# Token mixing, top-8 mixture-of-experts with capacity, then routed low-rank adapter head

A Trainium2 kernel in Tile, and a series of changes to it. Each change is traced through the code, then its result is given.

The first loop takes 32 blocks of 128 tokens. It mixes each block by matmul, stores it to `hbuf`, picks eight of 64 experts per token, and writes running counts and weights per expert to `ranks`, while `carried` copies `x` into `ybuf`. The expert loop finds each expert's 256 slots by looking up `ranks`, gathers their rows from `hbuf`, runs gate, up and down products with seven block products in place of eight, and scatters the results into `ybuf`. The last phase reads `ybuf` two blocks at a time and applies a head with routed low-rank adapters. The wrappers `pe`, `act`, `dve`, `pool` and `sync` keep instructions in code order, and tracked dependencies between tiles supply the semaphores between engines.

## The inputs

The reference program's inputs, by name, type and shape:

~~~text
x: float32 [32, 128, 1024]
itok_B_1_198: int32 [32]
itok_B_0_6: int32 [32]
L0_cond_weights: float32 [200, 128, 128]
L0_ffn_gate_w: float32 [64, 1024]
L0_ffn_wg: float32 [64, 1024, 384]
L0_ffn_wu: float32 [64, 1024, 384]
L0_ffn_wd: float32 [64, 384, 1024]
L1_cond_W: float32 [1024, 1024]
L1_cond_A: float32 [8, 16, 1024]
L1_cond_Bm: float32 [8, 1024, 16]
L1_cond_scalings: float32 [8]
L1_ffn_base_w: float32 [1024, 1024]
L1_ffn_base_b: float32 [1024]
L1_ffn_router_w: float32 [8, 1024]
L1_ffn_router_b: float32 [8]
L1_ffn_lora_A: float32 [8, 1024, 16]
L1_ffn_lora_B: float32 [8, 16, 1024]
~~~

## The kernel

This version passes the check below. Parts that the changes do not touch are left out, as marked.

~~~python
from contextlib import ExitStack
import concourse.bass as bass
import concourse.tile as tile
from concourse import mybir
from concourse.masks import make_identity
from concourse._compat import with_exitstack
F32 = mybir.dt.float32
I32 = mybir.dt.int32
U32 = mybir.dt.uint32
AF = mybir.ActivationFunctionType
ALU = mybir.AluOpType
AX = mybir.AxisListType
PSUM = bass.MemoryType.PSUM
DRAM = bass.MemoryType.DRAM
P = 128
NB = 32
NT = NB * P
H = 1024
HC = H // P
E = 64
K = 8
I = 384
IC = I // P
CAP = 256
NJ = CAP // P
LOW = -3.0e38
LORA_SCALING = 2.0
E2 = 8
R = 16
GB = 4
NX = E2 * R + E2
NO = H + NX
BLOCKS = [(0, 388), (388, 776), (776, NO)]
PIECES = [(0, 126), (126, 320), (320, 512)]
BW = 388
NS = BLOCKS[1][1]
NA = NX + R
HH = HC // 2
KC = HC + 2
NQP = NB // 2
Q = 32
NQ = P // Q
# ... lines 43 to 64 left out
):
    nc = tc.nc
    dram = ctx.enter_context(tc.tile_pool(name="dram", bufs=1, space=DRAM))
    const = ctx.enter_context(tc.tile_pool(name="const", bufs=1))
    comb = ctx.enter_context(tc.tile_pool(name="comb", bufs=1))
    hbuf = dram.tile([NT + P, H], F32, name="hbuf")
    ybuf = dram.tile([NT + P, H], F32, name="ybuf")
    ranks = dram.tile([E, NB + 1, 2, P], F32, name="ranks")
    cwbuf = dram.tile([P, HC, NS], F32, name="cwbuf")
    ident = const.tile([P, P], F32, name="ident")
    make_identity(nc, ident)
    ones = const.tile([P, P], F32, name="ones")
    nc.gpsimd.memset(ones, 1.0)
    pcol = const.tile([P, 1], F32, name="pcol")
# ... lines 79 to 81 left out
    iota_t = const.tile([P, P], F32, name="iota_t")
    nc.gpsimd.iota(
        iota_t, pattern=[[1, P]], base=0, channel_multiplier=0, allow_small_or_imprecise_dtypes=True
    )
    row0 = const.tile([P, E], F32, name="row0")
    nc.gpsimd.iota(
        row0,
        pattern=[[NB + 1, E]],
        base=0,
        channel_multiplier=0,
        allow_small_or_imprecise_dtypes=True,
    )
    slotc = const.tile([P, NJ], F32, name="slotc")
    nc.gpsimd.iota(
        slotc,
        pattern=[[P, NJ]],
        base=0,
        channel_multiplier=1,
        allow_small_or_imprecise_dtypes=True,
    )
    quad = const.tile([P, 1], F32, name="quad")
    over = const.tile([P, NQ - 1], F32, name="over")
    for q in range(1, NQ):
        nc.vector.tensor_scalar(over[:, q - 1 : q], pcol, float(q * Q), None, ALU.is_ge)
    nc.vector.tensor_reduce(quad, over, AX.X, ALU.add)
    inquad = const.tile([P, 1], F32, name="inquad")
    nc.vector.tensor_scalar(inquad, quad, -float(Q), pcol, ALU.mult, ALU.add)
    mytok = const.tile([P, 1], F32, name="mytok")
    nc.vector.tensor_scalar(mytok, inquad, float(NQ), quad, ALU.mult, ALU.add)
    upon = const.tile([P, P], F32, name="upon")
    nc.vector.tensor_scalar(upon, iota_t, mytok, None, ALU.is_ge)
    order = const.tile([P, P], F32, name="order")
    nc.vector.tensor_scalar(order, iota_t, mytok, None, ALU.is_equal)
    qrow = const.tile([P, 1], F32, name="qrow")
    nc.vector.tensor_scalar(qrow, quad, float(P), None, ALU.mult)
    qmask = const.tile([P, NQ], F32, name="qmask")
    nc.vector.tensor_scalar(qmask, iota_t[:, 0:NQ], quad, None, ALU.is_equal)
    spread = const.tile([P, P], F32, name="spread")
    nc.gpsimd.iota(
        spread,
        pattern=[[0, NQ], [1, Q]],
        base=0,
        channel_multiplier=0,
        allow_small_or_imprecise_dtypes=True,
    )
    nc.vector.tensor_scalar(spread, spread, inquad, None, ALU.is_equal)
    cond_i = const.tile([P, NB], I32, name="cond_i")
    nc.sync.dma_start(cond_i, cond.to_broadcast([P, NB]))
    cond_rows = const.tile([P, NB], I32, name="cond_rows")
    nc.vector.tensor_scalar(cond_rows, cond_i, float(P), pcol, ALU.mult, ALU.add)
    adapter_i = const.tile([P, NB], I32, name="adapter_i")
    scal_bc = const.tile([P, E2], F32, name="scal_bc")
    adapter_rows = const.tile([P, NB], I32, name="adapter_rows")
    adapter_f = const.tile([P, NB], F32, name="adapter_f")
    smask = const.tile([P, NB, E2], F32, name="smask")
    own = const.tile([P, HC], F32, name="own")
    far = const.tile([P, 1], F32, name="far")
    rb_bc = const.tile([P, E2], F32, name="rb_bc")
    G_sb = comb.tile([P, NO], F32, name="G_sb")
    wpool = ctx.enter_context(ExitStack())
    wts = wpool.enter_context(tc.tile_pool(name="wts", bufs=2, side="right"))
    fpool = ctx.enter_context(ExitStack())
    fs = fpool.enter_context(tc.tile_pool(name="fs", bufs=1))
    pf = fpool.enter_context(tc.tile_pool(name="pf", bufs=1, space=PSUM))
    slot_tok = fs.tile([P, E * NJ], I32, name="slot_tok")
    slot_w = fs.tile([P, E * NJ], F32, name="slot_w")
    slot_row = fs.tile([P, E * NJ * NQ], I32, name="slot_row")
    upto = fs.tile([P, E, NB], F32, name="upto")
    def head_block(n):
        lo, hi = BLOCKS[n]
        hw = wts.tile([P, HC * BW], F32, name=f"hw_{n}", tag="wg")
        hw = hw[:, 0 : HC * (hi - lo)].rearrange("p (j o) -> p j o", j=HC)
        sync.dma_start(hw, head_w[:, lo:hi].rearrange("(j p) o -> p j o", p=P))
        return hw
    def left_block(u, k, tag):
        wb = wts.tile([P, 3, HC, P], F32, name=f"WB_{u}_{k}", tag=tag)
        sync.dma_start(wb, WB[:, 3 * k : 3 * k + 3, :, :])
        return [wb[:, d, :, :] for d in range(3)]
    def multiplied(n, d, hw, left, pool, tag, pe):
        w = BLOCKS[n][1] - BLOCKS[n][0]
        pcw = pool.tile([P, 512], F32, name=f"pcw_{n}_{d}", tag=tag)[:, 0:w]
        for j in range(HC):
            if j == HC // 2:
                yield
            pe.matmul(pcw, left[d][:, j, :], hw[:, j, :], start=(j == 0), stop=(j == HC - 1))
        yield pcw
    def kept(ins):
        tc.keep_in_program_order(ins)
        return ins
    class InOrder:
        def __init__(self, engine):
            self.engine = engine
        def __getattr__(self, name):
            op = getattr(self.engine, name)
            return lambda *args, **kw: kept(op(*args, **kw))
# ... lines 177 to 179 left out
    def looked_up(es):
        n = len(es)
        u = es[0]
        some = upto[:, u : u + n, :]
        batch = fs.tile([P, n, NJ], F32, name=f"batch_{u}", tag="batch", bufs=3)
        rank = fs.tile([P, n, NJ], F32, name=f"rank_{u}", tag="rank", bufs=3)
        for j in range(NJ):
            past = fs.tile([P, n, NB], F32, name=f"past_{u}_{j}", tag="past")
            dve.tensor_scalar(past, some, slotc[:, j : j + 1], None, ALU.is_le)
            dve.tensor_reduce(batch[:, :, j], past, AX.X, ALU.add)
            dve.tensor_tensor(past, past, some, ALU.mult)
            dve.tensor_reduce(rank[:, :, j], past, AX.X, ALU.max)
            dve.tensor_scalar(
                rank[:, :, j], rank[:, :, j], -1.0, slotc[:, j : j + 1], ALU.mult, ALU.add
            )
        row = fs.tile([P, n, NJ], I32, name=f"row_{u}", tag="row", bufs=3)
        dve.tensor_tensor(
            row, batch, row0[:, u : u + n].unsqueeze(2).to_broadcast([P, n, NJ]), ALU.add
        )
        return {"u": u, "n": n, "batch": batch, "rank": rank, "row": row, "rk": None, "got": 0}
    def fetched(some, count):
        if some["rk"] is None:
            some["rk"] = fs.tile(
                [P, some["n"] * NJ, 2, P], F32, name=f"rkg_{some['u']}", tag="rkg"
            )
        for s in range(some["got"], some["got"] + count):
            kept(
                nc.gpsimd.indirect_dma_start(
                    out=some["rk"][:, s, :, :].rearrange("p i t -> p (i t)"),
                    out_offset=None,
                    in_=ranks.rearrange("e b i t -> (e b) (i t)"),
                    in_offset=bass.IndirectOffsetOnAxis(
                        ap=some["row"][:, s // NJ, s % NJ : s % NJ + 1], axis=0
                    ),
                )
            )
        some["got"] += count
    def found(some, lo, hi):
        u = some["u"] + lo
        n = (hi - lo) * NJ
        flat = some["batch"][:, lo:hi, :].rearrange("p e j -> p (e j)")
        rank = some["rank"][:, lo:hi, :].rearrange("p e j -> p (e j)")
        rk = some["rk"][:, lo * NJ : hi * NJ, :, :]
        hit = fs.tile([P, n, P], F32, name=f"hit_{u}", tag="hit")
        place = fs.tile([P, n], F32, name=f"place_{u}", tag="place")
        dve.tensor_tensor(
            hit, rk[:, :, 0, :], rank.unsqueeze(2).to_broadcast([P, n, P]), ALU.is_le
        )
        dve.tensor_reduce(place, hit, AX.X, ALU.add)
        yield
        dve.tensor_tensor(
            hit,
            iota_t.unsqueeze(1).to_broadcast([P, n, P]),
            place.unsqueeze(2).to_broadcast([P, n, P]),
            ALU.is_equal,
        )
        dve.tensor_tensor(hit, hit, rk[:, :, 1, :], ALU.mult)
        yield
        mine = slice(u * NJ, u * NJ + n)
        dve.tensor_reduce(slot_w[:, mine], hit, AX.X, ALU.add)
        empty = fs.tile([P, n], F32, name=f"empty_{u}", tag="empty")
        dve.tensor_scalar(empty, flat, float(NB), pcol, ALU.is_equal, ALU.mult)
        dve.tensor_tensor(place, place, empty, ALU.add)
        tok = fs.tile([P, n], F32, name=f"tok_{u}", tag="tok")
        dve.scalar_tensor_tensor(tok, flat, float(P), place, ALU.mult, ALU.add)
        quarter = fs.tile([P, n], F32, name=f"quarter_{u}", tag="quarter")
        dve.scalar_tensor_tensor(quarter, flat, float(NQ * P), place, ALU.mult, ALU.add)
        byq = fs.tile([P, n, NQ], F32, name=f"byq_{u}", tag="byq")
        dve.tensor_tensor(
            byq,
            quarter.unsqueeze(2).to_broadcast([P, n, NQ]),
            qmask.unsqueeze(1).to_broadcast([P, n, NQ]),
            ALU.mult,
        )
        dve.tensor_copy(slot_tok[:, mine], tok)
        some["byq"] = (u, n, byq)
    def rows_spread(some):
        u, n, byq = some["byq"]
        prow = pf.tile([P, 512], F32, name=f"prow_{u}", tag="prow")[:, 0 : n * NQ]
        pe.matmul(
            prow, spread, byq.rearrange("p s q -> p (s q)"), start=True, stop=True
        )
        some["prow"] = (slice(u * NJ * NQ, (u * NJ + n) * NQ), prow)
    def found_at_once(some, lo, hi):
        for _ in found(some, lo, hi):
            pass
    def placed(some):
        rows, prow = some["prow"]
        dve.tensor_scalar(slot_row[:, rows], prow, qrow, None, ALU.add)
    quarters = hbuf.rearrange("n (a w) -> (n a) w", a=NQ)
    def gathered(e):
        halves = []
        for j in range(NJ):
            xin = fs.tile([P, NQ, W4], F32, name=f"xin_{e}_{j}", tag="xin", bufs=4)
            for q in range(NQ):
                s = (e * NJ + j) * NQ + q
                kept(
                    nc.gpsimd.indirect_dma_start(
                        out=xin[:, q, :],
                        out_offset=None,
                        in_=quarters,
                        in_offset=bass.IndirectOffsetOnAxis(
                            ap=slot_row[:, s : s + 1], axis=0
                        ),
                    )
                )
            halves.append(xin)
        return halves
    ppool = ExitStack()
    pa_big = ppool.enter_context(tc.tile_pool(name="pa_big", bufs=4, space=PSUM))
    pa_sm = ppool.enter_context(tc.tile_pool(name="pa_sm", bufs=3, space=PSUM))
    with (
        tc.tile_pool(name="a1", bufs=1) as a1,
        tc.tile_pool(name="a6", bufs=6) as a6,
        tc.tile_pool(name="a2", bufs=2) as a2,
    ):
        xs, ws, hTs, hqs, plogs, tops, lefts_of, exs, masks, wts_of = ({} for _ in range(10))
        def loaded_batch(b):
            ws[b] = a6.tile([P, P], F32, name=f"w_{b}", tag="w_b")
            pool.indirect_dma_start(
                out=ws[b],
                out_offset=None,
                in_=cond_w,
                in_offset=bass.IndirectOffsetOnAxis(ap=cond_rows[:, b : b + 1], axis=0),
            )
            xs[b] = a6.tile([P, HC, P], F32, name=f"x_{b}", tag="x_q")
            queue = pool if 2 <= b < 6 else sync
            queue.dma_start(xs[b].rearrange("p j c -> p (j c)"), x_q[b])
        def carried(b):
            sync.dma_start(ybuf[b * P : (b + 1) * P, :], x[b])
        def mixed(b):
            hT = a2.tile([P, HC, P], F32, name=f"hT_{b}", tag="hT", bufs=4)
            x_b, w_b = xs.pop(b), ws.pop(b)
            for n in range(2):
                ph = pa_big.tile([P, HH, P], F32, name=f"ph_{b}_{n}", tag="big")
                for j in range(HH):
                    pe.matmul(ph[:, j, :], x_b[:, n * HH + j, :], w_b, start=True, stop=True)
                act.copy(hT[:, n * HH : (n + 1) * HH, :], ph)
            hTs[b] = hT
        def as_rows(b):
            hqs[b] = a2.tile([P, NQ, HC, Q], F32, name=f"hq_{b}", tag="hq", bufs=3)
            dve.transpose(
                hqs[b].rearrange("p b j c -> p j b c"),
                hTs[b].rearrange("p j (b i) -> p j b i", i=Q),
            )
        def stored(b):
            act.dma_start(
                hbuf[b * P : (b + 1) * P, :], hqs.pop(b).rearrange("p b j c -> p (b j c)")
            )
        def logits(b):
            g, t = divmod(b, GB)
            if t == 0:
                plogs[g] = pa_sm.tile([P, GB, E], F32, name=f"plog_{g}", tag="sm")
            hT = hTs[b]
            for j in range(HC):
                pe.matmul(
                    plogs[g][:, t, :],
                    hT[:, j, :],
# ... lines 338 to 341 left out
        def topped(b):
            g, t = divmod(b, GB)
            if t == 0:
                tops[g] = a2.tile([P, GB, K], F32, name=f"top_{g}", tag="top")
                lefts_of[g] = a2.tile([P, GB, E], F32, name=f"left_{g}", tag="left")
            dve.max(tops[g][:, t, :], plogs[g][:, t, :])
            dve.match_replace(lefts_of[g][:, t, :], tops[g][:, t, :], plogs[g][:, t, :], LOW)
            if t == GB - 1:
                nmax = a2.tile([P, GB], F32, name=f"nmax_{g}", tag="nmax")
                dve.tensor_scalar(nmax, tops[g][:, :, 0], -1.0, None, ALU.mult)
                masks[g] = a2.tile([P, GB, E], F32, name=f"mask_{g}", tag="mask")
                dve.tensor_scalar(masks[g], lefts_of[g], LOW, None, ALU.is_equal)
                exs[g] = nmax
        def powers(g):
            nmax = exs[g]
            exs[g] = a2.tile([P, GB, E], F32, name=f"ex_{g}", tag="ex")
            for t in range(GB):
                act.activation(
                    exs[g][:, t, :], plogs[g][:, t, :], AF.Exp, bias=nmax[:, t : t + 1]
                )
        def weights_of(g):
            wt = a2.tile([P, GB, E], F32, name=f"wt_{g}", tag="wt")
            dve.tensor_tensor(wt, exs[g], masks[g], ALU.mult)
            wsum = a2.tile([P, GB], F32, name=f"wsum_{g}", tag="wsum")
            dve.tensor_reduce(wsum, wt, AX.X, ALU.add)
            rsum = a2.tile([P, GB], F32, name=f"rsum_{g}", tag="rsum")
            dve.reciprocal(rsum, wsum)
            dve.tensor_tensor(wt, wt, rsum.unsqueeze(2).to_broadcast([P, GB, E]), ALU.mult)
            wts_of[g] = wt
        def counted(g):
            mask, wt = masks[g], wts_of[g]
            pcnt = pf.tile([P, 512], F32, name=f"pcnt_{g}", tag="prow")
            pcnt = pcnt[:, 0 : GB * E].rearrange("p (t e) -> p t e", t=GB)
            pe.matmul(pcnt, ones, mask, start=True, stop=True)
            for t in range(GB):
                b = g * GB + t
                if b == 0:
                    dve.tensor_copy(upto[:, :, b], pcnt[:, t, :])
                else:
                    dve.tensor_tensor(upto[:, :, b], upto[:, :, b - 1], pcnt[:, t, :], ALU.add)
            for i in range(2):
                rk_sb = a2.tile([E, 2, 2, P], F32, name=f"rk_{g}_{i}", tag="rk")
                prk = pa_sm.tile([E, 2, 2, P], F32, name=f"prk_{g}_{i}", tag="sm")
                for t in range(2):
                    pe.matmul(prk[:, t, 0, :], mask[:, 2 * i + t, :], upon, start=True, stop=True)
                    pe.matmul(prk[:, t, 1, :], wt[:, 2 * i + t, :], order, start=True, stop=True)
                act.copy(rk_sb, prk)
                two = slice(g * GB + 2 * i, g * GB + 2 * i + 2)
                act.dma_start(ranks[:, two, :, :], rk_sb)
        def combined(n, d):
            lo, hi = BLOCKS[n]
            halves = multiplied(n, d, hws[n], lefts, pa_big, "big", pe)
            next(halves)
            yield
            pcw = next(halves)
            if d < HC:
                cw = fs.tile([P, BW], F32, name=f"cw_{n}_{d}", tag="cw", bufs=3)[:, 0 : hi - lo]
                act.copy(cw, pcw)
                act.dma_start(cwbuf[:, d, lo:hi], cw)
            else:
                act.copy(G_sb[:, lo:hi], pcw)
            yield
        loaded_batch(0)
        gw_sb = a1.tile([P, HC, E], F32, name="gw_sb")
        sync.dma_start(gw_sb.rearrange("p j e -> p (j e)"), gate_w)
        for b in range(1, 6):
            loaded_batch(b)
        zeros = a1.tile([P, 256], F32, name="zeros")
        dve.memset(zeros, 0.0)
        pad = a1.tile([E, 2, P], F32, name="pad")
        dve.memset(pad[:, 0, :], float(NT))
        dve.memset(pad[:, 1, :], 0.0)
        rest = [(0, d) for d in range(HC + 1)]
        copies = iter(range(NB))
        def some_rows():
            for _ in combined(*rest.pop(0)):
                pass
        for b in range(NB):
# ... lines 420 to 428 left out
            if t == 0 and g >= 0:
                powers(g)
                weights_of(g)
            elif t == 1 and g >= 0:
                counted(g)
            if b + 6 < NB:
# ... lines 435 to 442 left out
            if b == 22:
                hws[1] = head_block(1)
            if b >= 10:
                carried(next(copies))
            if b in (8, 11, 14, 17, 20, 23, 26):
                some_rows()
            if b == 25:
                for buf in (hbuf, ybuf):
                    pool.dma_start(
                        buf[NT : NT + P, :].rearrange("p (n c) -> p n c", c=256),
                        zeros.unsqueeze(1).to_broadcast([P, H // 256, 256]),
                    )
                pool.dma_start(ranks[:, NB, :, :], pad)
# ... lines 456 to 467 left out
        counted(NB // GB - 1)
    part = {0: looked_up([0, 1, 2, 3])}
    fetched(part[0], 2 * NJ)
    nc.sync.dma_start(adapter_i, adapter.to_broadcast([P, NB]))
    nc.sync.dma_start(scal_bc, scal.to_broadcast([P, E2]))
    nc.sync.dma_start(rb_bc, router_b.to_broadcast([P, E2]))
    def batch_needs():
        dve.tensor_scalar(adapter_rows, adapter_i, float(P), pcol, ALU.mult, ALU.add)
        dve.tensor_copy(adapter_f, adapter_i)
        dve.tensor_tensor(
            smask,
            adapter_f.unsqueeze(2).to_broadcast([P, NB, E2]),
            iota_t[:, 0:E2].unsqueeze(1).to_broadcast([P, NB, E2]),
            ALU.is_equal,
        )
        dve.tensor_tensor(
            smask, smask, scal_bc.unsqueeze(1).to_broadcast([P, NB, E2]), ALU.mult
        )
        dve.tensor_scalar(own, iota_t[:, 0:HC], float(Q), inquad, ALU.mult, ALU.add)
        dve.tensor_scalar(far, quad, float(W4), None, ALU.mult)
        dve.tensor_scalar(own, own, far, None, ALU.add)
    with (
        tc.tile_pool(name="b1", bufs=1, reuse_waits="tile") as b1,
        tc.tile_pool(name="b2", bufs=2, reuse_waits="tile") as b2,
        ExitStack() as bpool,
    ):
        def columns(e, halves):
            xT = b2.tile([P, HC, CAP], F32, name=f"xT_{e}", tag="xT")
            for j in range(NJ):
                dve.transpose(
                    xT[:, :, j * P : (j + 1) * P].rearrange("p j (q r) -> p q j r", r=Q),
                    halves[j].rearrange("p q (j c) -> p q j c", c=Q),
                )
            return xT
        def loaded(e):
            wg_sb = wts.tile([P, HC * BW], F32, name=f"wg_{e}", tag="wg")
            queue = sync if e == 0 else nc.sync
            queue.dma_start(wg_sb[:, 0 : HC * I], wg[e])
            wg_sb = wg_sb[:, 0 : HC * I].rearrange("p (j i) -> p j i", j=HC)
            wu_sb = wts.tile([P, HC, I], F32, name=f"wu_{e}", tag="wu")
            queue.dma_start(wu_sb.rearrange("p j i -> p (j i)"), wu[e])
            if e == 0:
                for b in copies:
                    carried(b)
            wd_sb = wts.tile([P, IC, H], F32, name=f"wd_{e}", tag="wd")
            queue.dma_start(wd_sb.rearrange("p i h -> p (i h)"), wd[e])
            return wg_sb, wu_sb, wd_sb
        def weight_sums(e, wg_sb, wu_sb, right):
            b11, b21 = wg_sb[:, 0:HH, :], wg_sb[:, HH:HC, :]
            b12, b22 = wu_sb[:, 0:HH, :], wu_sb[:, HH:HC, :]
            t1, t2, t4 = (
                b1.tile([P, HH, I], F32, name=f"t{k}_{e}", tag=f"t{k}") for k in (1, 2, 4)
            )
            right.update({1: b11, 2: b21, 3: b22, 4: t4, 5: t1, 6: t2, 7: b12})
            yield dve.tensor_tensor(t1, b12, b11, ALU.subtract)
            yield dve.tensor_tensor(b12, b22, b12, ALU.subtract)
            yield dve.tensor_tensor(t2, b22, t1, ALU.subtract)
            yield dve.tensor_tensor(t4, b21, t2, ALU.subtract)
        def token_sums(e, xT, left):
            a11, a12 = xT[:, 0:HH, 0:P], xT[:, HH:HC, 0:P]
            a21, a22 = xT[:, 0:HH, P:CAP], xT[:, HH:HC, P:CAP]
            s1, s2, s4 = (
                b1.tile([P, HH, P], F32, name=f"s{k}_{e}", tag=f"s{k}") for k in (1, 2, 4)
            )
            left.update({1: a11, 2: a12, 3: s4, 4: a22, 5: s1, 6: s2, 7: a21})
            yield dve.tensor_tensor(s1, a21, a22, ALU.add)
            yield dve.tensor_tensor(a21, a11, a21, ALU.subtract)
            yield dve.tensor_tensor(s2, s1, a11, ALU.subtract)
            yield dve.tensor_tensor(s4, a12, s2, ALU.subtract)
        def product(into, k, left, right, js=range(HH), start=False, stop=False):
            for j in js:
                pe.matmul(
                    into,
                    left[k][:, j, :],
                    right[k][:, j, :],
                    start=(start and j == 0),
                    stop=(stop and j == HH - 1),
                    skip_group_check=True,
                )
        def bank(e, tag, width, bufs=1):
            return pb.tile([P, 512], F32, name=f"p{tag}_{e}", tag=tag, bufs=bufs)[:, 0:width]
        def kept_copy(e, name, src, width=I):
            out = b1.tile([P, width], F32, name=f"{name}_{e}", tag=name)
            act.copy(out, src)
            return out
        def sigmoid(e, name, gate):
            h = b1.tile([P, I], F32, name=f"{name}_{e}", tag=name)
            act.activation(h, gate, AF.Sigmoid)
            return h
        def added(one, other):
            dve.tensor_tensor(one, one, other, ALU.add)
            return one
        def weighed(e, j, h, up):
            s = e * NJ + j
            dve.scalar_tensor_tensor(h, h, slot_w[:, s : s + 1], up, ALU.mult, ALU.mult)
        def gated(e, x, p1, left, right, tokens, weights, downs):
            v = bank(e, "v", I)
            product(v, 5, left, right, start=True)
            p5 = kept_copy(e, "p5", v)
            late = e == 0
            for _ in range(0 if late else 2):
                next(weights, None)
            for _ in downs:
                pass
            product(x, 6, left, right)
            u2 = kept_copy(e, "u2", x)
            y = bank(e, "y", I)
            product(y, 2, left, right, start=True, stop=True)
            gate1 = added(p1, y)
            product(x, 7, left, right)
            u3 = kept_copy(e, "u3", x)
            h1 = sigmoid(e, "h1", gate1)
            next(tokens, None)
            if e == 0:
                rows_spread(part[0])
                placed(part[0])
            dve.tensor_tensor(h1, h1, gate1, ALU.mult)
            up2 = added(u3, p5)
            product(v, 3, left, right, stop=True)
            up1 = added(u2, v)
            weighed(e, 0, h1, up1)
            searched(e)
            product(x, 4, left, right, stop=True)
            h2 = sigmoid(e, "h2", x)
            gate2 = kept_copy(e, "gate2", x)
            dve.tensor_tensor(h2, h2, gate2, ALU.mult)
            weighed(e, 1, h2, up2)
            next(tokens, None)
            next(tokens, None)
            for _ in range(3 if late else 0 if e in find or e in look else 1):
                next(weights, None)
            return h1, h2
        def turned(e, j, h):
            pt = pb.tile([P, 4, P], F32, name=f"pth_{e}_{j}", tag="pth")
            for i in range(IC):
                pe.transpose(pt[:, i, :], h[:, i * P : (i + 1) * P], ident)
            hT = b1.tile([P, IC + j, P], F32, name=f"hT{j}_{e}", tag=f"hT{j}")
            act.copy(hT[:, 0:IC, :], pt[:, 0:IC, :])
            return hT
        def down_sums(e, wd_sb, right):
            b11, b12 = wd_sb[:, 0, 0:512], wd_sb[:, 0, 512:H]
            b21, b22 = wd_sb[:, 1, 0:512], wd_sb[:, 1, 512:H]
            t1, t2, t4 = (
                b1.tile([P, 512], F32, name=f"td{k}_{e}", tag=f"td{k}") for k in (1, 2, 4)
            )
            right.update({1: b11, 2: b21, 3: b22, 4: t4, 5: t1, 6: t2, 7: b12})
            yield dve.tensor_tensor(t1, b12, b11, ALU.subtract)
            yield dve.tensor_tensor(t2, b22, t1, ALU.subtract)
            yield dve.tensor_tensor(b12, b22, b12, ALU.subtract)
            yield dve.tensor_tensor(t4, b21, t2, ALU.subtract)
        def down(e, h, wd_sb, right, following, tokens, weights):
            def term(into, left, cols, start=False, stop=False):
                pe.matmul(into, left, cols, start=start, stop=stop, skip_group_check=True)
# ... lines 621 to 636 left out
            s1, s2, s4 = (
                b1.tile([P, P], F32, name=f"sd{k}_{e}", tag=f"sd{k}") for k in (1, 2, 4)
# ... lines 639 to 650 left out
            o = [b2.tile([P, H], F32, name=f"o_{e}_{j}", tag=f"o{j}", bufs=1) for j in range(NJ)]
            y = bank(f"{e}d", "y", 512)
            term(y, hT0[:, 1, :], right[2], start=True)
            v = bank(f"{e}d", "v", 512)
            term(v, hT1[:, 2, :], third[1], start=True)
            term(x, s2, right[6])
            u2 = kept_copy(e, "u2d", x, 512)
            term(v, s1, right[5])
            p5 = kept_copy(e, "p5d", v, 512)
            term(y, hT0[:, 2, :], third[0], stop=True)
            term(x, hT1[:, 0, :], right[7])
            u3 = kept_copy(e, "u3d", x, 512)
            dve.tensor_tensor(o[0][:, 0:512], p1, y, ALU.add)
            term(v, s4, right[3])
            term(v, hT1[:, 3, :], third[1], stop=True)
            dve.tensor_tensor(o[1][:, 512:H], u3, p5, ALU.add)
            term(x, hT1[:, 1, :], right[4])
            term(x, hT1[:, 2, :], third[0], stop=True)
            dve.tensor_tensor(o[0][:, 512:H], u2, v, ALU.add)
            act.copy(o[1][:, 0:512], x)
            return x1, q1, o
        fetch, find, place, look = {}, {}, {}, {}
# ... lines 673 to 679 left out
            if k > 1:
                look[max(4 * k - 10, 0)] = k
        search = {}
        def searched(e):
            for k in find.get(e, ()):
                if k not in search:
                    search[k] = found(part[k], 0, 4)
                next(search[k], None)
            if e in look:
                part[look[e]] = looked_up(list(range(4 * look[e], 4 * look[e] + 4)))
        mine = loaded(0)
        left, right = {}, {}
        for d in range(HC + 1):
            step = combined(1, d)
            next(step)
            if d == 1:
                batch_needs()
            elif d == 2:
                found_at_once(part[0], 0, 1)
                rows_spread(part[0])
                placed(part[0])
                xin = gathered(0)
            elif d == 3:
                fetched(part[0], 2 * NJ)
                found_at_once(part[0], 1, 2)
                rows_spread(part[0])
                for _ in weight_sums(0, *mine[:2], right):
                    pass
                placed(part[0])
                halves = gathered(1)
                xT = columns(0, xin)
                for _ in token_sums(0, xT, left):
                    pass
            next(step)
        ppool.close()
        pb = bpool.enter_context(tc.tile_pool(name="pb", bufs=1, space=PSUM, reuse_waits="tile"))
        x1 = bank(0, "x", I, bufs=3)
        product(x1, 1, left, right, start=True)
        p1 = kept_copy(0, "p1", x1)
        found_at_once(part[0], 2, 4)
        part[1] = looked_up([4, 5, 6, 7])
        fetched(part[1], 4 * NJ)
        for e in range(E):
            wd_sb = mine[2]
            following = ({}, {})
            tokens = weights = iter(())
            if e + 1 < E:
                mine = loaded(e + 1)
                xT = columns(e + 1, halves)
                tokens = token_sums(e + 1, xT, following[0])
                weights = weight_sums(e + 1, *mine[:2], following[1])
            if 0 < e < E - 2:
                halves = gathered(e + 2)
            downs = {}
            h = gated(e, x1, p1, left, right, tokens, weights, down_sums(e, wd_sb, downs))
            if e == 0:
                halves = gathered(e + 2)
            left, right = following
            x1, p1, o = down(e, h, wd_sb, downs, following if e + 1 < E else None, tokens, weights)
            for j in range(NJ):
                s = e * NJ + j
                kept(
                    nc.gpsimd.indirect_dma_start(
                        out=ybuf,
                        out_offset=bass.IndirectOffsetOnAxis(ap=slot_tok[:, s : s + 1], axis=0),
                        in_=o[j],
# ... lines 746 to 749 left out
                if j == 0:
                    for k, count in fetch.get(e, ()):
                        fetched(part[k], count)
    fpool.close()
    c1 = ctx.enter_context(tc.tile_pool(name="c1", bufs=1, reuse_waits="tile"))
    c2 = ctx.enter_context(tc.tile_pool(name="c2", bufs=2, reuse_waits="tile"))
    pc_p = ctx.enter_context(tc.tile_pool(name="pc_p", bufs=4, space=PSUM, reuse_waits="tile"))
    pc_x = ctx.enter_context(tc.tile_pool(name="pc_x", bufs=1, space=PSUM, reuse_waits="tile"))
    pc_t = ctx.enter_context(tc.tile_pool(name="pc_t", bufs=2, space=PSUM, reuse_waits="tile"))
    X0 = c1.tile([P, KC, 2 * P], F32, name="X_0", tag="X")
    chan = c1.tile([P, 2, 512], F32, name="chan")
    BM = c1.tile([P, KC, 2, 512], F32, name="BM")
    pxw = [c1.tile([P, HC, NA], F32, name=f"pxw_{i}") for i in range(2)]
    step = c1.tile([P, HC], F32, name="step")
# ... lines 764 to 770 left out
    t1, t2, t4 = (c1.tile([P, KC // 2, 512], F32, name=f"ts{k}") for k in (1, 2, 4))
    def rows_of(k):
        return BM.rearrange("p (c k) n w -> p k c n w", k=2)[:, k]
    def map_sums(lo, hi):
        b11, b12 = rows_of(0)[:, :, 0, lo:hi], rows_of(0)[:, :, 1, lo:hi]
        b21, b22 = rows_of(1)[:, :, 0, lo:hi], rows_of(1)[:, :, 1, lo:hi]
        yield dve.tensor_tensor(t1[:, :, lo:hi], b12, b11, ALU.subtract)
        dve.tensor_tensor(t2[:, :, lo:hi], b22, t1[:, :, lo:hi], ALU.subtract)
        dve.tensor_tensor(b12, b22, b12, ALU.subtract)
        yield dve.tensor_tensor(t4[:, :, lo:hi], b21, t2[:, :, lo:hi], ALU.subtract)
# ... lines 781 to 789 left out
    def with_ones(d, lo, hi, src):
        dve.scalar_tensor_tensor(
            BM[:, d, :, lo:hi], chan[:, :, lo:hi], own[:, d : d + 1], src, ALU.is_equal, ALU.add
        )
    def loaded_x1(q, side):
        rows = ybuf[q * 2 * P : (q + 1) * 2 * P, :]
        xq = side.tile([P, 2 * NQ, W4], F32, name=f"xq_{q}", tag="xq", bufs=1)
        for a in range(NQ):
            nc.sync.dma_start(
                xq[a * Q : (a + 1) * Q, :, :],
                rows[:, a * W4 : (a + 1) * W4].rearrange("(q r) w -> r q w", r=Q),
            )
        return xq
    def own_maps(q):
        ab = c2.tile([P, 2, HC * R], F32, name=f"ab_{q}", tag="ab")
        for t in range(2):
            b = 2 * q + t
            pool.indirect_dma_start(
                out=ab[:, t, :],
                out_offset=None,
                in_=AT,
                in_offset=bass.IndirectOffsetOnAxis(ap=adapter_rows[:, b : b + 1], axis=0),
            )
        return ab
    def turned_x1(q, xq, side):
        X = X0 if q == 0 else side.tile([P, KC, 2 * P], F32, name=f"X_{q}", tag="X", bufs=1)
        for t in range(2):
            dve.transpose(
                X[:, 0:HC, t * P : (t + 1) * P].rearrange("p j (q r) -> p q j r", r=Q),
                xq[:, t * NQ : (t + 1) * NQ, :].rearrange("p q (j c) -> p q j c", c=Q),
            )
        return X
    def inner(q, X, ab):
        px = pc_x.tile([P, 2, NA], F32, name=f"px_{q}", tag="px")
# ... lines 824 to 835 left out
        pxs = c2.tile([P, 2, NX], F32, name=f"pxs_{q}", tag="pxs")
        act.copy(pxs, px[:, :, 0:NX])
        xm = c2.tile([P, 2, E2, R], F32, name=f"xm_{q}", tag="xm")
# ... lines 839 to 845 left out
    def turned_in(q, X, chunk, m):
        pt = pc_t.tile([P, 2, P], F32, name=f"pt_{q}_{chunk}", tag="pt")
        for t in range(2):
            pe.transpose(pt[:, t, :], m[:, t].rearrange("p e r -> p (e r)"), ident)
        act.copy(X[:, chunk, :], pt.rearrange("p t c -> p (t c)"))
    def corrected(q, X, pxs):
        pg = pc_x.tile([P, 2, NX], F32, name=f"pg_{q}", tag="pg")
        for t in range(2):
            pe.matmul(
                pg[:, t, :],
                X[:, HC + 1, t * P : (t + 1) * P],
                G_sb[:, 0:NX],
                start=True,
                stop=True,
            )
        return pg
    def routed(q, pxs, pg):
        dve.tensor_tensor(pxs, pxs, pg, ALU.add)
        lg = c2.tile([P, 2, E2], F32, name=f"lg_{q}", tag="lg")
# ... lines 865 to 867 left out
        nmax = c2.tile([P, 2], F32, name=f"nmaxc_{q}", tag="nmaxc")
        dve.tensor_reduce(nmax, lg, AX.X, ALU.max, negate=True)
        ex = c2.tile([P, 2, E2], F32, name=f"exc_{q}", tag="exc")
        top = c2.tile([P, 2, 8], F32, name=f"topc_{q}", tag="topc")
        idx = c2.tile([P, 2, 8], U32, name=f"idxc_{q}", tag="idxc")
# ... lines 873 to 877 left out
        idxf = c2.tile([P, 2, 2], F32, name=f"idxfc_{q}", tag="idxfc")
        dve.tensor_copy(idxf, idx[:, :, 0:2])
        tsum = c2.tile([P, 2], F32, name=f"tsumc_{q}", tag="tsumc")
        dve.tensor_reduce(tsum, top[:, :, 0:2], AX.X, ALU.add)
        rtop = c2.tile([P, 2], F32, name=f"rtopc_{q}", tag="rtopc")
        dve.reciprocal(rtop, tsum)
        gv = c2.tile([P, 2, 2], F32, name=f"gv_{q}", tag="gv")
# ... lines 885 to 892 left out
        pick = c2.tile([P, 2, 2, E2], F32, name=f"pick_{q}", tag="pick")
# ... lines 894 to 903 left out
        gate = c2.tile([P, 2, E2], F32, name=f"gate_{q}", tag="gate")
        dve.tensor_tensor(gate, pick[:, :, 0, :], pick[:, :, 1, :], ALU.add)
        mid = c2.tile([P, 2, E2, R], F32, name=f"mid_{q}", tag="mid")
# ... lines 907 to 913 left out
    def token_sums2(q, X):
        A = X.rearrange("p (c k) t -> p k c t", k=2)
        a11, a12 = A[:, 0, :, 0:P], A[:, 1, :, 0:P]
        a21, a22 = A[:, 0, :, P : 2 * P], A[:, 1, :, P : 2 * P]
        s1, s2, s4 = (
            c1.tile([P, KC // 2, P], F32, name=f"ss{k}_{q}", tag=f"ss{k}") for k in (1, 2, 4)
        )
        dve.tensor_tensor(s1, a21, a22, ALU.add)
        dve.tensor_tensor(s2, s1, a11, ALU.subtract)
        dve.tensor_tensor(a21, a11, a21, ALU.subtract)
        dve.tensor_tensor(s4, a12, s2, ALU.subtract)
        return {1: a11, 2: a12, 3: s4, 4: a22, 5: s1, 6: s2, 7: a21}
# ... lines 926 to 951 left out
    for d in range(HC + 1):
# ... lines 953 to 958 left out
        if d == 3:
            X = turned_x1(0, xq, c1)
# ... lines 961 to 974 left out
    c3 = ctx.enter_context(tc.tile_pool(name="c3", bufs=1, side="right", reuse_waits="tile"))
    bias = c3.tile([P, 2, 512], F32, name="bias")
# ... lines 977 to 979 left out
    for q in range(NQP):
# ... lines 981 to 983 left out
        def product2(k):
            bank = pc_p.tile([P, 512], F32, name=f"pr_{u}_{k}", tag="pp")
            for c in range(KC // 2):
                pe.matmul(
                    bank, left[k][:, c, :], right[k][:, c, :], start=(c == 0), stop=(c == KC // 2 - 1)
                )
            return bank
        def summed(name, one, other, out=None):
            if out is None:
                out = c3.tile([P, 512], F32, name=f"{name}_{u}", tag=name)
            dve.tensor_tensor(out, one, other, ALU.add)
            return out
        o = [c3.tile([P, H], F32, name=f"out{t}_{u}", tag=f"out{t}", bufs=2) for t in range(2)]
        rows = [slice((2 * q + t) * P, (2 * q + t + 1) * P) for t in range(2)]
        if more:
            X = turned_x1(q + 1, xq, side)
# ... lines 1000 to 1044 left out
):
# ... lines 1046 to 1055 left out
    def by_quarter(v):
        return v.reshape(NQ, HC, Q, -1).transpose(0, 2, 1, 3).reshape(P, HC, -1)
# ... lines 1058 to 1084 left out
    for name, v in ins.items():
        v = np.ascontiguousarray(v)
        arrays[f"in_{name}"] = v
        args.append(
            nc.dram_tensor(
# ... lines 1090 to 1092 left out
    args.append(nc.dram_tensor("out_y", (NT, H), F32, kind="ExternalOutput").ap())
# ... lines 1094 to 1098 left out
~~~

## The check

Each version is built for the chip and then run in the instruction-level simulator with its race detector on. The run must end, and the outputs must be finite and agree with the reference within bounds. A version can fail by a data race (a PSUM bank conflict among them), a semaphore race, a deadlock, NaN or inf, wrong values, a read of memory that it has not written, or a refusal by the build. The simulator fills memory that was never written with NaN and refuses most reads of bytes that still belong to an earlier tile. Tile gives a tile its slot at its first write; tiles of one tag take their slots in the order in which the code first writes them, while other ready work may be reordered; a deadlock over slots is found when the kernel is built.

## Change 1, to the kernel above

This one passes the check and is taken as given; some later changes start from it.

~~~diff
--- before.py
+++ after.py
@@ -501,7 +501,7 @@
             return xT
         def loaded(e):
             wg_sb = wts.tile([P, HC * BW], F32, name=f"wg_{e}", tag="wg")
-            queue = sync if e == 0 else nc.sync
+            queue = act if e == 0 else nc.sync
             queue.dma_start(wg_sb[:, 0 : HC * I], wg[e])
             wg_sb = wg_sb[:, 0 : HC * I].rearrange("p (j i) -> p j i", j=HC)
             wu_sb = wts.tile([P, HC, I], F32, name=f"wu_{e}", tag="wu")
~~~

## Change 2, on top of change 1

~~~diff
--- before.py
+++ after.py
@@ -305,8 +305,8 @@
             xs[b] = a6.tile([P, HC, P], F32, name=f"x_{b}", tag="x_q")
             queue = pool if 2 <= b < 6 else sync
             queue.dma_start(xs[b].rearrange("p j c -> p (j c)"), x_q[b])
-        def carried(b):
-            sync.dma_start(ybuf[b * P : (b + 1) * P, :], x[b])
+        def carried(b, queue):
+            queue.dma_start(ybuf[b * P : (b + 1) * P, :], x[b])
         def mixed(b):
             hT = a2.tile([P, HC, P], F32, name=f"hT_{b}", tag="hT", bufs=4)
             x_b, w_b = xs.pop(b), ws.pop(b)
@@ -443,7 +443,7 @@
             if b == 22:
                 hws[1] = head_block(1)
             if b >= 10:
-                carried(next(copies))
+                carried(next(copies), sync)
             if b in (8, 11, 14, 17, 20, 23, 26):
                 some_rows()
             if b == 25:
@@ -507,8 +507,7 @@
             wu_sb = wts.tile([P, HC, I], F32, name=f"wu_{e}", tag="wu")
             queue.dma_start(wu_sb.rearrange("p j i -> p (j i)"), wu[e])
             if e == 0:
-                for b in copies:
-                    carried(b)
+                queue = sync
             wd_sb = wts.tile([P, IC, H], F32, name=f"wd_{e}", tag="wd")
             queue.dma_start(wd_sb.rearrange("p i h -> p (i h)"), wd[e])
             return wg_sb, wu_sb, wd_sb
@@ -569,6 +568,9 @@
                 next(weights, None)
             for _ in downs:
                 pass
+            if e == 0:
+                placed(part[0])
+                stepped(e)
             product(x, 6, left, right)
             u2 = kept_copy(e, "u2", x)
             y = bank(e, "y", I)
@@ -578,9 +580,6 @@
             u3 = kept_copy(e, "u3", x)
             h1 = sigmoid(e, "h1", gate1)
             next(tokens, None)
-            if e == 0:
-                rows_spread(part[0])
-                placed(part[0])
             dve.tensor_tensor(h1, h1, gate1, ALU.mult)
             up2 = added(u3, p5)
             product(v, 3, left, right, stop=True)
@@ -680,11 +679,14 @@
             if k > 1:
                 look[max(4 * k - 10, 0)] = k
         search = {}
-        def searched(e):
+        def stepped(e):
             for k in find.get(e, ()):
                 if k not in search:
                     search[k] = found(part[k], 0, 4)
                 next(search[k], None)
+        def searched(e):
+            if e > 0:
+                stepped(e)
             if e in look:
                 part[look[e]] = looked_up(list(range(4 * look[e], 4 * look[e] + 4)))
         mine = loaded(0)
@@ -696,27 +698,32 @@
                 batch_needs()
             elif d == 2:
                 found_at_once(part[0], 0, 1)
+            elif d == 3:
+                found_at_once(part[0], 1, 2)
+            next(step)
+            if d in (2, 3):
                 rows_spread(part[0])
                 placed(part[0])
+            if d == 2:
                 xin = gathered(0)
+                fetched(part[0], 2 * NJ)
             elif d == 3:
-                fetched(part[0], 2 * NJ)
-                found_at_once(part[0], 1, 2)
-                rows_spread(part[0])
+                halves = gathered(1)
                 for _ in weight_sums(0, *mine[:2], right):
                     pass
-                placed(part[0])
-                halves = gathered(1)
                 xT = columns(0, xin)
                 for _ in token_sums(0, xT, left):
                     pass
-            next(step)
+            if d > 1:
+                for b in [b for b, _ in zip(copies, range(2))]:
+                    carried(b, act)
         ppool.close()
         pb = bpool.enter_context(tc.tile_pool(name="pb", bufs=1, space=PSUM, reuse_waits="tile"))
         x1 = bank(0, "x", I, bufs=3)
         product(x1, 1, left, right, start=True)
         p1 = kept_copy(0, "p1", x1)
         found_at_once(part[0], 2, 4)
+        rows_spread(part[0])
         part[1] = looked_up([4, 5, 6, 7])
         fetched(part[1], 4 * NJ)
         for e in range(E):
~~~

The remaining `ybuf` copies move to `act`, two per step from `d` of 2, expert 0's `wd_sb` load returns to `sync`, and the placing and searching of slots are reordered. Two things are to be checked: whether `slot_row` holds an expert's rows before `gathered` reads them, and whether every block number left in `copies` reaches `carried`.

In the step for `d` of 2, `found_at_once(part[0], 0, 1)` makes `byq` for expert 0. `rows_spread` multiplies it into `prow`, and `placed` writes columns 0 to 7 of `slot_row`. `gathered(0)` reads s = 0 to 7 and stands after that write. The step for 3 fills columns 8 to 15 before `gathered(1)`. `placed(part[0])` in `gated` fills 16 to 31 before `gathered(e + 2)`. Each of these gathers finds its rows.

`carried(next(copies), sync)` runs for b = 10 to 31, which uses blocks 0 to 21 and leaves 22 to 31. `zip(copies, range(2))` asks `copies` first. In its third round it takes a number, finds `range(2)` empty and drops that number. Step 2 carries 22 and 23 and loses 24; step 3 loses 27; step 4 loses 30; step 5 carries 31.

No other printed line puts `x[24]` into `ybuf`, and the scatter of `o[j]` brings only expert outputs. Rows 3072 to 3199 therefore start from the NaN fill. `loaded_x1` with q = 12 reads rows 3072 to 3327, block 24 beside the carried block 25, and meets it before blocks 27 and 30.

Verdict: it produces NaN or inf.

Result: the version produced NaN or inf.

~~~text
NonfiniteError: ybuf_64 has 32768 nan elements, 50%
~~~

## Change 3, on top of change 1

~~~diff
--- before.py
+++ after.py
@@ -110,8 +110,14 @@
     nc.vector.tensor_scalar(mytok, inquad, float(NQ), quad, ALU.mult, ALU.add)
     upon = const.tile([P, P], F32, name="upon")
     nc.vector.tensor_scalar(upon, iota_t, mytok, None, ALU.is_ge)
-    order = const.tile([P, P], F32, name="order")
-    nc.vector.tensor_scalar(order, iota_t, mytok, None, ALU.is_equal)
+    tokrow = const.tile([P, P], F32, name="tokrow")
+    nc.gpsimd.iota(
+        tokrow,
+        pattern=[[1, NQ], [NQ, Q]],
+        base=0,
+        channel_multiplier=0,
+        allow_small_or_imprecise_dtypes=True,
+    )
     qrow = const.tile([P, 1], F32, name="qrow")
     nc.vector.tensor_scalar(qrow, quad, float(P), None, ALU.mult)
     qmask = const.tile([P, NQ], F32, name="qmask")
@@ -229,7 +235,7 @@
         yield
         dve.tensor_tensor(
             hit,
-            iota_t.unsqueeze(1).to_broadcast([P, n, P]),
+            tokrow.unsqueeze(1).to_broadcast([P, n, P]),
             place.unsqueeze(2).to_broadcast([P, n, P]),
             ALU.is_equal,
         )
@@ -305,8 +311,8 @@
             xs[b] = a6.tile([P, HC, P], F32, name=f"x_{b}", tag="x_q")
             queue = pool if 2 <= b < 6 else sync
             queue.dma_start(xs[b].rearrange("p j c -> p (j c)"), x_q[b])
-        def carried(b):
-            sync.dma_start(ybuf[b * P : (b + 1) * P, :], x[b])
+        def carried(b, queue):
+            queue.dma_start(ybuf[b * P : (b + 1) * P, :], x[b])
         def mixed(b):
             hT = a2.tile([P, HC, P], F32, name=f"hT_{b}", tag="hT", bufs=4)
             x_b, w_b = xs.pop(b), ws.pop(b)
@@ -384,7 +390,7 @@
                 prk = pa_sm.tile([E, 2, 2, P], F32, name=f"prk_{g}_{i}", tag="sm")
                 for t in range(2):
                     pe.matmul(prk[:, t, 0, :], mask[:, 2 * i + t, :], upon, start=True, stop=True)
-                    pe.matmul(prk[:, t, 1, :], wt[:, 2 * i + t, :], order, start=True, stop=True)
+                    pe.transpose(prk[:, t, 1, :], wt[:, 2 * i + t, :], ident)
                 act.copy(rk_sb, prk)
                 two = slice(g * GB + 2 * i, g * GB + 2 * i + 2)
                 act.dma_start(ranks[:, two, :, :], rk_sb)
@@ -443,7 +449,7 @@
             if b == 22:
                 hws[1] = head_block(1)
             if b >= 10:
-                carried(next(copies))
+                carried(next(copies), sync)
             if b in (8, 11, 14, 17, 20, 23, 26):
                 some_rows()
             if b == 25:
@@ -507,8 +513,7 @@
             wu_sb = wts.tile([P, HC, I], F32, name=f"wu_{e}", tag="wu")
             queue.dma_start(wu_sb.rearrange("p j i -> p (j i)"), wu[e])
             if e == 0:
-                for b in copies:
-                    carried(b)
+                queue = sync
             wd_sb = wts.tile([P, IC, H], F32, name=f"wd_{e}", tag="wd")
             queue.dma_start(wd_sb.rearrange("p i h -> p (i h)"), wd[e])
             return wg_sb, wu_sb, wd_sb
@@ -569,6 +574,9 @@
                 next(weights, None)
             for _ in downs:
                 pass
+            if e == 0:
+                placed(part[0])
+                stepped(e)
             product(x, 6, left, right)
             u2 = kept_copy(e, "u2", x)
             y = bank(e, "y", I)
@@ -578,9 +586,6 @@
             u3 = kept_copy(e, "u3", x)
             h1 = sigmoid(e, "h1", gate1)
             next(tokens, None)
-            if e == 0:
-                rows_spread(part[0])
-                placed(part[0])
             dve.tensor_tensor(h1, h1, gate1, ALU.mult)
             up2 = added(u3, p5)
             product(v, 3, left, right, stop=True)
@@ -680,11 +685,14 @@
             if k > 1:
                 look[max(4 * k - 10, 0)] = k
         search = {}
-        def searched(e):
+        def stepped(e):
             for k in find.get(e, ()):
                 if k not in search:
                     search[k] = found(part[k], 0, 4)
                 next(search[k], None)
+        def searched(e):
+            if e > 0:
+                stepped(e)
             if e in look:
                 part[look[e]] = looked_up(list(range(4 * look[e], 4 * look[e] + 4)))
         mine = loaded(0)
@@ -696,27 +704,32 @@
                 batch_needs()
             elif d == 2:
                 found_at_once(part[0], 0, 1)
+            elif d == 3:
+                found_at_once(part[0], 1, 2)
+            next(step)
+            if d in (2, 3):
                 rows_spread(part[0])
                 placed(part[0])
+            if d == 2:
                 xin = gathered(0)
+                fetched(part[0], 2 * NJ)
             elif d == 3:
-                fetched(part[0], 2 * NJ)
-                found_at_once(part[0], 1, 2)
-                rows_spread(part[0])
+                halves = gathered(1)
                 for _ in weight_sums(0, *mine[:2], right):
                     pass
-                placed(part[0])
-                halves = gathered(1)
                 xT = columns(0, xin)
                 for _ in token_sums(0, xT, left):
                     pass
-            next(step)
+            if d > 1:
+                for _, b in zip(range(2), copies):
+                    carried(b, act)
         ppool.close()
         pb = bpool.enter_context(tc.tile_pool(name="pb", bufs=1, space=PSUM, reuse_waits="tile"))
         x1 = bank(0, "x", I, bufs=3)
         product(x1, 1, left, right, start=True)
         p1 = kept_copy(0, "p1", x1)
         found_at_once(part[0], 2, 4)
+        rows_spread(part[0])
         part[1] = looked_up([4, 5, 6, 7])
         fetched(part[1], 4 * NJ)
         for e in range(E):
~~~

Routing weights are now transposed through `ident` and matched against a new `tokrow`, the leftover `ybuf` copies go to `act` in pairs, and slot placing and searching are reordered. Two things are to be checked: whether `tokrow` gives, for each column of the transposed `wt`, the token number that `place` counts in, and whether every block left in `copies` reaches `carried`.

By `mytok`, partition p = 32·quad + inquad holds token 4·inquad + quad. `pe.transpose` puts partition p of `wt` into column p of `prk[:, t, 1, :]`. The pattern `[[1, NQ], [NQ, Q]]` steps 1 over 4 outside and 4 over 32 inside, so column 32·q + r of `tokrow` holds q + 4·r: the same number, each of 0 to 127 once. `upon` compares `iota_t` with `mytok`, so the counts that `place` is taken from run over token numbers. `hit` keeps exactly the column with that token's weight.

The main loop hands blocks 0 to 21 to `carried`, one per b from 10 to 31, and 22 to 31 remain. `zip(range(2), copies)` asks `range(2)` first, so its third round ends before `copies` is touched. Steps `d` = 2 to 6 carry two blocks each, ten in all; steps 7 and 8 find `copies` empty. These copies precede the expert scatter in the code, and the tracked dependency on `ybuf` orders the two. `placed(part[0])` also still precedes `gathered(0)`, `gathered(1)` and `gathered(e + 2)`.

Verdict: it passes the check.

Result: the version passed the check.

## Change 4, on top of change 3

~~~diff
--- before.py
+++ after.py
@@ -110,14 +110,8 @@
     nc.vector.tensor_scalar(mytok, inquad, float(NQ), quad, ALU.mult, ALU.add)
     upon = const.tile([P, P], F32, name="upon")
     nc.vector.tensor_scalar(upon, iota_t, mytok, None, ALU.is_ge)
-    tokrow = const.tile([P, P], F32, name="tokrow")
-    nc.gpsimd.iota(
-        tokrow,
-        pattern=[[1, NQ], [NQ, Q]],
-        base=0,
-        channel_multiplier=0,
-        allow_small_or_imprecise_dtypes=True,
-    )
+    order = const.tile([P, P], F32, name="order")
+    nc.vector.tensor_scalar(order, iota_t, mytok, None, ALU.is_equal)
     qrow = const.tile([P, 1], F32, name="qrow")
     nc.vector.tensor_scalar(qrow, quad, float(P), None, ALU.mult)
     qmask = const.tile([P, NQ], F32, name="qmask")
@@ -235,7 +229,7 @@
         yield
         dve.tensor_tensor(
             hit,
-            tokrow.unsqueeze(1).to_broadcast([P, n, P]),
+            iota_t.unsqueeze(1).to_broadcast([P, n, P]),
             place.unsqueeze(2).to_broadcast([P, n, P]),
             ALU.is_equal,
         )
@@ -390,7 +384,7 @@
                 prk = pa_sm.tile([E, 2, 2, P], F32, name=f"prk_{g}_{i}", tag="sm")
                 for t in range(2):
                     pe.matmul(prk[:, t, 0, :], mask[:, 2 * i + t, :], upon, start=True, stop=True)
-                    pe.transpose(prk[:, t, 1, :], wt[:, 2 * i + t, :], ident)
+                    pe.matmul(prk[:, t, 1, :], wt[:, 2 * i + t, :], order, start=True, stop=True)
                 act.copy(rk_sb, prk)
                 two = slice(g * GB + 2 * i, g * GB + 2 * i + 2)
                 act.dma_start(ranks[:, two, :, :], rk_sb)
@@ -507,7 +501,7 @@
             return xT
         def loaded(e):
             wg_sb = wts.tile([P, HC * BW], F32, name=f"wg_{e}", tag="wg")
-            queue = act if e == 0 else nc.sync
+            queue = sync if e == 0 else nc.sync
             queue.dma_start(wg_sb[:, 0 : HC * I], wg[e])
             wg_sb = wg_sb[:, 0 : HC * I].rearrange("p (j i) -> p j i", j=HC)
             wu_sb = wts.tile([P, HC, I], F32, name=f"wu_{e}", tag="wu")
~~~

The `order` matmul and the `iota_t` comparison replace the transpose and `tokrow`, and expert 0's `wg_sb` and `wu_sb` loads return to `sync`. Two things are to be checked: whether the `wts` slots for expert 0's loads are freed without work queued behind them on `sync`, and whether the columns `order` produces are in the token order that `found` matches against `place`.

`hw_0` and `hw_1` hold the two "wg" slots, and the other earlier `wts` tiles that the printed code makes are the left blocks. Their readers are the matmuls of `combined`. For `combined(1, d)`, `head_block(1)` was issued on `sync` at b = 22. Seven printed `some_rows()` calls reach `d` = 6 by b = 26, so the third left block, which covers 6 to 8, was issued too. All inputs lie ahead of expert 0's loads on `sync`. The `pcw` tiles are emptied by `act.copy`, and `act` also issues `carried(b, act)`, which reads only `x`. `weight_sums` waits for the loads on `dve`, but the `found_at_once` work that `rows_spread` needs comes earlier on `dve`. Behind the two loads stands the `wd_sb` load, which `combined` never reads. The slots are freed independently of it.

`order` is one where `iota_t` equals `mytok`, so `wt` transposed times `order` gives in column i the weight of the partition whose token is i. `upon` uses the same `mytok`, so `place` is a token number. `found` compares `iota_t`, whose column i is i, with `place`, and selects that weight.

Verdict: it passes the check.

Result: the version passed the check.
